# A change to a kernel

A Trainium2 kernel in raw Bass. Each change is traced through the code before it is run; then its result is given, and at the end why.

## The inputs

From the reference program:

~~~python
kernel_name = 'mk_flamingo_gated_d2_seqx_r8_3b3645'
~~~

The reference program's inputs, by name, type and shape:

~~~text
x: float32 [16, 100, 128]
ctx_1024: float32 [16, 1444, 128]
g_xattn: float32 [2]
g_ffn: float32 [2]
L0_xattn_ln_m_w: float32 [128]
L0_xattn_ln_m_b: float32 [128]
L0_xattn_ln_l_w: float32 [128]
L0_xattn_ln_l_b: float32 [128]
L0_xattn_Wq: float32 [128, 512]
L0_xattn_Wkv: float32 [128, 1024]
L0_xattn_Wout: float32 [512, 128]
L0_ffn_weight: float32 [128, 128]
L0_ffn_aux_weight1: float32 [128, 128]
L0_ffn_aux_weight2: float32 [128, 128]
L0_ffn_bias: float32 [128]
L1_xattn_Wq: float32 [1024, 128]
L1_xattn_Wk: float32 [1024, 128]
L1_xattn_Wv: float32 [1024, 128]
L1_xattn_Wo: float32 [128, 1024]
L1_xattn_bo: float32 [128]
L1_ffn_W_in: float32 [128, 128]
L1_ffn_in_norm_w: float32 [128]
L1_ffn_Wr: float32 [8, 128]
L1_ffn_expert_bias: float32 [8]
L1_ffn_Wg: float32 [8, 512, 128]
L1_ffn_Wu: float32 [8, 512, 128]
L1_ffn_Wd: float32 [8, 128, 512]
L1_ffn_enorm_w: float32 [8, 128]
L1_ffn_out_norm_w: float32 [128]
L1_ffn_W_out: float32 [128, 128]
~~~

## The kernel

This version passes the check below. Parts that the changes do not touch are left out, as marked.

~~~python
from contextlib import ExitStack
import concourse.bass as bass
from concourse import mybir
F32 = mybir.dt.float32
F16 = mybir.dt.float16
ALU = mybir.AluOpType
ACT = mybir.ActivationFunctionType
AX = mybir.AxisListType
P = 128
B, NQ, C = 16, 100, 128
NK = 1444
KT = (NK + P - 1) // P
KLAST = NK - (KT - 1) * P
CH = NK // 4
DH = 64
LN_EPS = 1e-5
RMS_EPS = 1.1920928955078125e-07
E, FF = 8, 512
FT = FF // P
WSCALE = 256.0
GROUP = 4
class Layer:
    def __init__(self, index, heads, with_latents):
        self.index = index
        self.heads = heads
        self.lat = with_latents
        self.T = (heads * NQ + P - 1) // P
        self.N = 2 * self.T
        self.KT = KT + (1 if with_latents else 0)
        self.groups = (self.KT + GROUP - 1) // GROUP
        self.qgroups = heads // GROUP
# ... lines 32 to 38 stand in the diff
            self.sched[n].append(("Z", 0 if 3 <= n < self.T + 3 else 1, (n - 3) % self.T))
            if n % self.T == 3 and n < self.N:
                self.sched[n].append(("O", 1 - n // self.T, n // self.T))
            if n < self.N:
                t, into = n % self.T, 1 - n // self.T
                if first_q <= t < first_q + self.qgroups:
                    self.sched[n].append(("Q", into, t - first_q))
# ... lines 46 to 51 left out
L0 = Layer(0, 8, True)
L1 = Layer(1, 16, False)
LOOPS = B // 2
class Count:
# ... lines 56 to 58 left out
    def at(self, layer, i, n, k=0):
        per = self.per[layer.index]
        return i * (per * layer.N) + (self.base[layer.index] + per * n + k)
def flamingo_kernel(nc, a):
    ctx = ExitStack()
    with ctx:
        def sb(name, shape, dt=F32):
            return ctx.enter_context(nc.sbuf_tensor(name, shape, dt))
        def sem(name):
            return ctx.enter_context(nc.semaphore(name))
        x = sb("x", [P, B + 1, C])
        xq = sb("xq", [P, B + 1, C])
        xqT = sb("xqT", [P, (B + 1) * NQ])
        tmp = sb("tmp", [P, B, C])
        raw = sb("raw", [P, 2, KT, C])
# ... lines 74 to 78 left out
        QW = L1.T * P
        QThi = sb("QThi", [P, 2, QW], F16)
        QTlo = sb("QTlo", [P, 2, QW], F16)
# ... lines 82 to 86 left out
        Amat = sb("Amat", [P, L0.heads + L1.heads, C])
        Mmat = sb("Mmat", [P, L0.heads + L1.heads, C])
        ident = sb("ident", [P, P])
        mx = sb("mx", [P, 2, 4])
        negm = sb("negm", [P, 2])
# ... lines 92 to 98 stand in the diff
        lnmw = sb("lnmw", [P, C])
        lnmb = sb("lnmb", [P, C])
        lnlw = sb("lnlw", [P, C])
        lnlb = sb("lnlb", [P, C])
        fbias = sb("fbias", [P, C])
        obias = sb("obias", [P, C])
        innw = sb("innw", [P, C])
        outnw = sb("outnw", [P, C])
        enw = sb("enw", [P, E, C])
        ebias = sb("ebias", [P, E])
        gin = sb("gin", [P, 4])
        gt = sb("gt", [P, 4])
        small = sb("small", [P, 8, B])
# ... lines 112 to 116 left out
        var_k = sb("var_k", [P, KT])
        minus_half = sb("minus_half", [P, B])
# ... lines 119 to 126 left out
        wraw = sb("wraw", [P, 48, C])
        wT = sb("wT", [P, 20, C])
        score = ctx.enter_context(nc.psum_tensor("score", [P, 4, 512], F32))
        turn = ctx.enter_context(nc.psum_tensor("turn", [P, 2, 512], F32))
        vbank = ctx.enter_context(nc.psum_tensor("vbank", [P, 512], F32))
        side = ctx.enter_context(nc.psum_tensor("side", [P, 512], F32))
        S = {n: sem(n) for n in """waited down_copied null_ready score_copied var_ready rstd_ready ms_ready coef_ready acc_ready act_ready ahi_ready alo_ready coef_step ctx_in0 ctx_in1 down_ready dve_chain
            exp_done ffn_biased ffn_tanh fold_done fold_ready gates_tanh glue_T_done
            glue_T_ready gu_ready h_hi h_split ident_ready logits_ready max_part moe_in0
            moe_in1 negm_ready normed out_in params_in piece_done piece_hi piece_ready
# ... lines 137 to 143 stand in the diff
        exp_c = Count(1, 1, credit=1)
        turned_c = Count(L0.groups, L1.groups, extra=1)
        pthi_c = Count(L0.groups, L1.groups, extra=1)
        ptlo_c = Count(L0.groups, L1.groups, extra=1, credit=2)
        rinv_c = Count(1, 1, extra=1, credit=1)
        v_c = Count(1, 1, extra=2, credit=1)
        z_c = Count(1, 1, extra=2, credit=1)
        class PieceCount:
# ... lines 152 to 160 left out
            def at(self, layer, i, m):
                done = sum(s[0] in self.kinds for s in (layer.flat + layer.tail)[:m])
                return i * self.loop[layer.index] + (self.start[layer.index] + self.pro[layer.index] + done)
        every = PieceCount("ZOQX")
        split = PieceCount("QX")
# ... lines 166 to 168 left out
        PREPARED = B + 1
        def prepared(layer, i, ahead, per=1):
            return i * (2 * per) + (PREPARED * layer.index + ahead + 1) * per
        def loaded(layer, i, ahead):
            if ahead % 2:
                return i * 32 + (LOOPS * layer.index + 1) * 32
# ... lines 175 to 199 stand in the diff
        @block.sync
# ... lines 201 to 220 stand in the diff
                sp.dma_start(wraw[:, at:at + n, :], src).then_inc(S["weights_in"], 16)
            for s, w in enumerate(("L0_ffn_weight", "L0_ffn_aux_weight1", "L0_ffn_aux_weight2",
# ... lines 223 to 239 stand in the diff
                        sp.wait_ge(S["values_done"], prepared(L, i, par))
                        sp.sem_inc(S["waited"], 1)
                        m = operands_complete(L, 1) if par else 0
                        sp.wait_ge(S["piece_done"], every.at(L, i, m))
                        sp.sem_inc(S["waited"], 1)
                        load(c[bass.ds(2 * i + 2 + par, 1), :, :].rearrange("a k c -> (a k) c"), par)
                sp.wait_ge(S["values_done"], prepared(L, LOOPS - 1, 0))
                sp.wait_ge(S["piece_done"], every.at(L, LOOPS - 1, 0))
                load(c[0], 0)
            def load_expert(ep, e):
                for at, src in ((0, a["L1_ffn_Wg"][bass.ds(e, 1)].rearrange("a (k p) d -> p (a k) d", p=P)),
# ... lines 251 to 253 left out
                    sp.dma_start(wraw[:, at:at + FT, :], src).then_inc(S[f"moe_in{ep}"], 16)
            sp.wait_ge(S["fold_done"], FOLDS)
            load_expert(0, 0)
            load_expert(1, 1)
            with sp.Fori(0, E // 2 - 1) as i:
                for ep in range(2):
                    sp.wait_ge(S["w_lo"], i * 6 + 3 * (ep + 1))
                    sp.sem_inc(S["waited"], 1)
                    load_expert(ep, 2 * i + 2 + ep)
            sp.wait_ge(S["w_lo"], 3 * (E - 1))
            load_expert(0, 0)
            sp.wait_ge(S["moe_in0"], 48 * (E // 2 + 1))
            sp.wait_ge(S["x_final"], 1)
            sp.dma_start(a["out"].rearrange("b q c -> q b c"), x[:NQ, 1:, :]).then_inc(S["out_in"], 16)
            sp.wait_ge(S["out_in"], 16)
# ... lines 269 to 286 stand in the diff
                last = nc.gpsimd.memset(iota8[:, e:e + 1], float(e - E))
            last.then_inc(S["zeros_ready"], 1)
            def prepare(L, i, ahead, bq):
                par = ahead % 2
                X = raw[:, par, :, :]
                done = prepared(L, i, ahead)
                if L.lat:
                    pool.wait_ge(S["stats_ready"], done)
                    nc.gpsimd.tensor_tensor(rstd_k[:, :], var_k[:, :], minus_half[:, 0:KT], ALU.pow).then_inc(S["scaled"], 1)
                    pool.wait_ge(S["scaled"], prepared(L, i, ahead, 3) - 2)
                    pool.sem_inc(S["waited"], 1)
# ... lines 298 to 301 left out
                    pool.wait_ge(S["scaled"], prepared(L, i, ahead, 3) - 1)
                    nc.gpsimd.tensor_tensor(X, X, lnmw[:, :].unsqueeze(1).to_broadcast([P, KT, C]),
                                            ALU.mult).then_inc(S["scaled"], 1)
                    pool.wait_ge(S["scaled"], prepared(L, i, ahead, 3))
                    nc.gpsimd.tensor_tensor(X, X, lnmb[:, :].unsqueeze(1).to_broadcast([P, KT, C]),
                                            ALU.add).then_inc(S["normed"], 1)
                    pool.wait_ge(S["normed"], done)
                pool.wait_ge(S["values_hi"], done)
                last = nc.gpsimd.tensor_tensor(Xlo[:, par, 0:KT, :], X, Xhi[:, par, 0:KT, :], ALU.subtract)
                if L.lat:
                    nc.gpsimd.tensor_tensor(Xlo[:NQ, par, KT, :],
                                            xq[:NQ, bass.ds(bq, 1), :].rearrange("p a c -> p (a c)"),
                                            Xhi[:NQ, par, KT, :], ALU.subtract)
                    last = nc.gpsimd.tensor_tensor(XTlo[:, par, LATC], xqT[:, bass.ds(bq * NQ, NQ)],
                                                   XThi[:, par, LATC], ALU.subtract)
                last.then_inc(S["values_done"], 1)
            def power(n):
                pool.wait_ge(S["var_ready"], n)
                nc.gpsimd.tensor_tensor(small[:NQ, 2, :], small[:NQ, 1, :], minus_half[:NQ, :],
                                        ALU.pow).then_inc(S["rstd_ready"], 1)
# ... lines 322 to 334 stand in the diff
                    prepare(L, i, 2, 2 * i + 2)
            power(5)
            power(6)
            with pool.Fori(0, E // 2) as i:
                for J in range(CHUNKS + 2):
                    for f in range(FT):
                        if J < CHUNKS:
                            u = J * FT + f
                            pool.wait_ge(S["ahi_ready"], i * UNITS + u + 1)
                            nc.gpsimd.tensor_tensor(alo[:, J % 2, f, :], actf[:, u % 2, :], ahi[:, J % 2, f, :],
                                                    ALU.subtract).then_inc(S["alo_ready"], 1)
                        if J >= 2 and f == 2:
                            d = J % 2
                            pool.wait_ge(S["ms_ready"], i * CHUNKS + J - 1)
                            nc.gpsimd.tensor_tensor(coef[:NQ, d, 1, :], coef[:NQ, d, 0, :], minus_half[:NQ, 0:GROUP],
                                                    ALU.pow).then_inc(S["coef_ready"], 1)
            power(7)
        @block.tensor
        def _(pe):
            mm, tr = nc.tensor.matmul, nc.tensor.transpose
# ... lines 355 to 366 stand in the diff
                last.then_inc(S["fold_ready"], 1)
            for s, m in enumerate((0, 3, 4)):
                tr(side[:, s * P:(s + 1) * P], Wsm[:, m, :], ident[:, :])
            tr(side[:, 3 * P:3 * P + E], Wsm[0:E, 5, :], ident[0:E, 0:E]).then_inc(S["small_ready"], 1)
            pe.wait_ge(S["small_done"], 1)
            mm(side[:, 0:P], Wsm[:, 1, :], WsmT[:, 0, :], start=True, stop=True).then_inc(S["small_ready"], 1)
            pe.wait_ge(S["small_done"], 2)
            mm(side[:, 0:P], Wf[:, 0, :], Wsm[:, 2, :], start=True, stop=True).then_inc(S["small_ready"], 1)
# ... lines 375 to 388 stand in the diff
                def piece(i, idx, kind, par, k, bq):
                    pe.wait_ge(S["piece_done"], idx)
                    if kind == "Q":
                        for s in range(GROUP):
                            last = mm(side[:, s * NQ:(s + 1) * NQ], Amat[:, A0 + k * GROUP + s, :],
                                      xqT[:, bass.ds(bq * NQ, NQ)] if i is not None else xqT[:, 0:NQ],
                                      start=True, stop=True)
                    elif kind == "X":
# ... lines 397 to 405 left out
                for m, (kind, par, k) in enumerate(L.prologue):
                    if kind == "X":
                        if L.lat:
                            pe.wait_ge(S["normed"], prepared(L, 0, 0))
                        else:
                            pe.wait_ge(S["ctx_in0"], loaded(L, 0, 0))
                    piece(None, every.prologue(L, m), kind, par, k, 0)
                def scores(i, n, c):
                    bp, t = n // L.T, n % L.T
                    if t == 0 and c == 0:
                        m = operands_complete(L, 1) if bp else 0
                        pe.wait_ge(S["piece_done"], every.at(L, i, m))
                        pe.wait_ge(S["values_done"], prepared(L, i, bp))
                    if c % 2 == 0:
                        pe.wait_ge(S["score_copied"], copied_c.at(L, i, n - 1, c // 2 + 1))
# ... lines 421 to 431 left out
                def turn_group(i, n, k):
                    pe.wait_ge(S["exp_done"], exp_c.at(L, i, n))
                    pe.wait_ge(S["pt_lo"], ptlo_c.at(L, i, n, k - 1))
# ... lines 435 to 438 left out
                    last.then_inc(S["turned"], 1)
                def values(i, n, kts):
                    q, vp = n % 2, (n - 2) // L.T % 2
                    if kts[0] == 0:
                        pe.wait_ge(S["z_scaled"], z_c.at(L, i, n))
                        pe.wait_ge(S["pt_lo"], ptlo_c.at(L, i, n))
# ... lines 445 to 451 left out
                def step(i, n, m):
                    cuts = [range(0, 4), range(4, 9), range(9, L.KT)]
                    early = L.early
                    for c in range(4):
# ... lines 456 to 459 left out
                        if c == 1:
                            pe.wait_ge(S["z_scaled"], z_c.at(L, i, n))
# ... lines 462 to 467 left out
                    for kind, par, k in L.sched[n][1:]:
                        m += 1
                        if kind == "X":
                            if L.lat:
                                pe.wait_ge(S["normed"], prepared(L, i, 2 - par))
                            else:
                                pe.wait_ge(S[f"ctx_in{par}"], loaded(L, i, 2 - par))
# ... lines 475 to 491 left out
            pe.wait_ge(S["glue_T_done"], 2 * GLUE)
            def token_matmul(weights):
                for k in range(GLUE):
# ... lines 495 to 498 left out
                    last.then_inc(S["token_mm"], 1)
            token_matmul(Wf[:, 1, :])
            glue_transposes(2)
            pe.wait_ge(S["glue_T_done"], 3 * GLUE)
            attention(L1)
            glue_transposes(3)
            pe.wait_ge(S["glue_T_done"], 4 * GLUE)
            token_matmul(WsmT[:, 1, :])
            glue_transposes(4)
            pe.wait_ge(S["glue_T_done"], 5 * GLUE)
# ... lines 509 to 556 left out
            glue_transposes(5)
            pe.wait_ge(S["glue_T_done"], 6 * GLUE)
            token_matmul(WsmT[:, 2, :])
        @block.scalar
        def _(act):
            fn = nc.scalar.activation
# ... lines 563 to 570 stand in the diff
                act.wait_ge(S["fold_ready"], n + 1)
                _, dst, scale, _ = group
                src = score[:, n % 4, :].rearrange("p (s c) -> p s c", c=P)
                fn(dst, src, ACT.Copy, scale=scale).then_inc(S["fold_done"], 1)
            act.wait_ge(S["small_ready"], 1)
            fn(WsmT[:, 0:3, :], side[:, 0:3 * P].rearrange("p (s c) -> p s c", c=P), ACT.Copy)
            fn(WsmT[:, 3, 0:E], side[:, 3 * P:3 * P + E], ACT.Copy).then_inc(S["small_done"], 1)
            for s in range(2):
                act.wait_ge(S["small_ready"], 2 + s)
                fn(Wf[:, s, :], side[:, 0:P], ACT.Copy).then_inc(S["small_done"], 1)
            def glue_copies(n):
                for k in range(GLUE):
                    act.wait_ge(S["glue_T_ready"], n * GLUE + k + 1)
# ... lines 584 to 589 stand in the diff
                    if kind == "Q":
                        fn(QThi[:, par, qcols(k)], side[:, 0:GROUP * NQ], ACT.Copy).then_inc(S["piece_hi"], 1)
                    else:
                        cols = slice(k * GROUP * P, (k + 1) * GROUP * P)
                        fn(XThi[:, par, cols], side[:, :], ACT.Copy).then_inc(S["piece_hi"], 1)
                def values_hi(i, ahead, bq):
                    par = ahead % 2
                    if L.lat:
                        act.wait_ge(S["normed"], prepared(L, i, ahead))
                        fn(Xhi[:NQ, par, KT, :], xq[:NQ, bass.ds(bq, 1), :].rearrange("p a c -> p (a c)"), ACT.Copy)
                        fn(XThi[:, par, LATC], xqT[:, bass.ds(bq * NQ, NQ)], ACT.Copy)
                    else:
                        act.wait_ge(S[f"ctx_in{par}"], loaded(L, i, ahead))
                    fn(Xhi[:, par, 0:KT, :], raw[:, par, :, :], ACT.Copy).then_inc(S["values_hi"], 1)
                act.wait_ge(S["zeros_ready"], 1)
# ... lines 605 to 608 left out
                def step(i, n, m):
                    def pt_hi(groups):
                        for k in groups:
                            act.wait_ge(S["turned"], turned_c.at(L, i, n, k + 1))
                            if k == 0:
                                act.wait_ge(S["v_ready"], v_c.at(L, i, n))
# ... lines 615 to 623 left out
                    if n < L.N:
                        p = n % 2
                        act.wait_ge(S["negm_ready"], negm_c.at(L, i, n, 1))
# ... lines 627 to 632 left out
                    if n <= L.N + 1:
                        act.wait_ge(S["v_ready"], v_c.at(L, i, n, 1))
                        act.wait_ge(S["rinv_ready"], rinv_c.at(L, i, n))
                        fn(Zs[:, n % 2, :], vbank[:, 0:C], ACT.Copy, scale=rinv[:, n % 2:n % 2 + 1]).then_inc(S["z_scaled"], 1)
                    if n < L.N and n % L.T == L.values_at:
                        ahead = n // L.T + 1
# ... lines 639 to 656 left out
            act.wait_ge(S["glue_T_done"], 5 * GLUE)
            fn(hThi[:, 0:B * NQ], xqT[:, 0:B * NQ], ACT.Copy).then_inc(S["h_hi"], 1)
            act.wait_ge(S["route_ready"], 1)
            fn(route[:NQ, 5, :], route[:NQ, 4, :], ACT.Exp).then_inc(S["route_exp"], 1)
            def weights_hi(ep, k, value):
                act.wait_ge(S["w_turned"], value)
                fn(wThi[:, ep, k, :], side[:, :], ACT.Copy, scale=WSCALE).then_inc(S["w_hi"], 1)
            for k in range(3):
                weights_hi(0, k, k + 1)
            with act.Fori(0, E // 2) as i:
                for J in range(CHUNKS + 2):
                    for f in range(FT):
                        if J < CHUNKS:
                            u = J * FT + f
                            act.wait_ge(S["gu_ready"], i * UNITS + u + 1)
                            fn(sil[:, u % 2, :], score[:, (u % 2) * 2, 0:4 * NQ], ACT.Silu,
                               scale=1.0 / WSCALE).then_inc(S["sil_ready"], 1)
                        if J >= 2 and f < 2:
                            D = J - 2
# ... lines 676 to 681 left out
                            for s in (2 * f, 2 * f + 1):
                                last = fn(sqs[:NQ, D % 2, s, :], dsb[:NQ, D % 2, s, :], ACT.Square,
                                          scale=1.0 / WSCALE ** 2, accum_out=ssq[:NQ, D % 2, s:s + 1])
# ... lines 685 to 691 left out
        def _(dve):
            v = nc.vector
            chain, norms = [0], [0]
            def link(ins):
                chain[0] += 1
                ins.then_inc(S["dve_chain"], 1)
                dve.wait_ge(S["dve_chain"], chain[0])
            dve.sem_inc(S["pt_lo"], 2)
            dve.sem_inc(S["score_copied"], 2)
# ... lines 701 to 724 stand in the diff
            v.memset(PThi[:, 0, :], 0.0)
            v.memset(PTlo[:, 0, :], 0.0)
            v.memset(ZT[:, 1, :], 0.0)
            v.memset(Zs[:, :, :], 0.0)
# ... lines 729 to 760 stand in the diff
                        v.tensor_tensor(QTlo[:, par, qcols(k)], side[:, 0:GROUP * NQ], QThi[:, par, qcols(k)],
                                        ALU.subtract).then_inc(S["piece_done"], 1)
                    else:
# ... lines 764 to 771 stand in the diff
                    out = prob[:, n % 2, cols]
                    if len(banks.shape) == 3:
                        out = out.rearrange("p (b c) -> p b c", b=2)
                    return v.tensor_scalar(out, banks, 1.0, None, ALU.mult, ALU.max, accum_out=mx[:, n % 2, part:part + 1])
                def pt_lo(i, n, k):
                    dve.wait_ge(S["pt_hi"], pthi_c.at(L, i, n, k + 1))
                    w = min(GROUP, L.KT - k * GROUP) * P
                    out = slice(k * GROUP * P, k * GROUP * P + w)
                    v.tensor_tensor(PTlo[:, (n - 1) % 2, out], turn[:, (n * L.groups + k) % 2, 0:w],
# ... lines 781 to 786 stand in the diff
                    _, par, k = L.sched[n][0]
                    dve.wait_ge(S["piece_ready"], every.at(L, i, m) + 1)
                    v.tensor_copy(ZT[:, par, k * P:(k + 1) * P], side[:, 0:P]).then_inc(S["piece_done"], 1)
                    if n <= L.N:
                        pt_lo(i, n, 0)
                    if n < L.N:
                        dve.wait_ge(S["score_ready"], score_c.at(L, i, n, 2))
                        last = copy_max(n, score[:, 2:4, 0:CH], slice(2 * CH, NK), 1)
# ... lines 795 to 797 left out
                        dve.wait_ge(S["score_copied"], copied_c.at(L, i, n, 2))
                        v.reduce_max(negm[:, p:p + 1], mx[:, p, 0:L.maxes], AX.X, negate=True).then_inc(S["negm_ready"], 1)
# ... lines 800 to 802 left out
                    for kind, par, k in L.sched[n][1:]:
# ... lines 804 to 806 left out
                        else:
                            dve.wait_ge(S["piece_ready"], every.at(L, i, m) + 1)
                            xb = x[:NQ, bass.ds(2 * i + k, 1), :].rearrange("p a c -> p (a c)")
                            v.tensor_tensor(xb, side[:NQ, 0:C], xb, ALU.add).then_inc(S["piece_done"], 1)
                    if n <= L.N:
                        dve.wait_ge(S["z_scaled"], z_c.at(L, i, n))
                        dve.wait_ge(S["exp_done"], exp_c.at(L, i, n))
                        src = lsum[:, q, 0:1]
                        if L.sums > 1:
                            v.tensor_tensor(lall[:, q:q + 1], lsum[:, q, 0:1], lsum[:, q, 1:2], ALU.add).then_inc(S["sum_ready"], 1)
                            dve.wait_ge(S["sum_ready"], i * L.N + (n + 1))
                            src = lall[:, q:q + 1]
# ... lines 819 to 826 stand in the diff
                    for n in range(L.N):
                        m = step(i, n, m)
                for n in range(L.N, L.N + 3):
                    m = step(LOOPS - 1, n, m)
# ... lines 831 to 859 stand in the diff
            st = [small[:NQ, k, :] for k in range(8)]
            def each(s):
                return s.unsqueeze(2).to_broadcast([NQ, B, E])
            io = iota8[:NQ, :].unsqueeze(1).to_broadcast([NQ, B, E])
            dve.wait_ge(S["logits_ready"], 1)
            link(v.tensor_copy(R[0], vbank[:NQ, 0:B * E].rearrange("p (b e) -> p b e", e=E)))
            link(v.tensor_tensor(R[1], R[0], ebias[:NQ, :].unsqueeze(1).to_broadcast([NQ, B, E]), ALU.add))
# ... lines 867 to 886 left out
            def weights_lo(ep, k, value):
                dve.wait_ge(S["w_hi"], value)
                v.scalar_tensor_tensor(out=wTlo[:, ep, k, :], in0=side[:, :], scalar=WSCALE, in1=wThi[:, ep, k, :],
                                       op0=ALU.mult, op1=ALU.subtract).then_inc(S["w_lo"], 1)
            for k in range(3):
                weights_lo(0, k, k + 1)
            with dve.Fori(0, E // 2) as i:
                for J in range(CHUNKS + 3):
                    for f in range(FT):
                        if J < CHUNKS:
# ... lines 897 to 899 left out
                            v.tensor_tensor(actf[:, u % 2, :], score[:, (u % 2) * 2 + 1, 0:4 * NQ], sil[:, u % 2, :],
                                            ALU.mult).then_inc(S["act_ready"], 1)
# ... lines 902 to 905 left out
                        if J >= 3:
# ... lines 907 to 910 left out
                            if f == 0:
                                dve.wait_ge(S["coef_ready"], i * CHUNKS + D + 1)
                                gate = route[:NQ, 0, :].rearrange("p (b e) -> p b e", e=E)[:, j * 4:(j + 1) * 4, bass.ds(e, 1)]
                                v.scalar_tensor_tensor(out=coef[:NQ, d, 2, :].unsqueeze(2),
                                                       in0=coef[:NQ, d, 1, :].unsqueeze(2), scalar=1.0 / WSCALE ** 2,
                                                       in1=gate, op0=ALU.mult, op1=ALU.mult).then_inc(S["coef_step"], 1)
# ... lines 917 to 920 left out
                            if f == 3:
                                last.then_inc(S["coef_step"], 1)
                                dve.wait_ge(S["coef_step"], base + 2)
                                v.tensor_tensor(tmp[:NQ, j * 4:(j + 1) * 4, :], tmp[:NQ, j * 4:(j + 1) * 4, :],
                                                term[:NQ, d, :, :], ALU.add).then_inc(S["acc_ready"], 1)
                        if 2 <= J < CHUNKS + 2 and f == 1:
                            dve.wait_ge(S["sq_ready"], i * CHUNKS + J - 1)
                            v.tensor_scalar(coef[:NQ, J % 2, 0, :], ssq[:NQ, J % 2, :], 1.0 / C, RMS_EPS, ALU.mult,
                                            ALU.add).then_inc(S["ms_ready"], 1)
                    if J < CHUNKS and J % 4 < 3:
# ... lines 931 to 939 stand in the diff
                last = v.scalar_tensor_tensor(out=xk, in0=score[:NQ, k, :].rearrange("p (s c) -> p s c", c=C),
                                              scalar=gt[:NQ, 3:4], in1=xk, op0=ALU.mult, op1=ALU.add)
            last.then_inc(S["x_final"], 1)
_INS = ['x', 'ctx_1024', 'g_xattn', 'g_ffn', 'L0_xattn_ln_m_w', 'L0_xattn_ln_m_b', 'L0_xattn_ln_l_w',
        'L0_xattn_ln_l_b', 'L0_xattn_Wq', 'L0_xattn_Wkv', 'L0_xattn_Wout', 'L0_ffn_weight', 'L0_ffn_aux_weight1',
        'L0_ffn_aux_weight2', 'L0_ffn_bias', 'L1_xattn_Wq', 'L1_xattn_Wk', 'L1_xattn_Wv', 'L1_xattn_Wo',
        'L1_xattn_bo', 'L1_ffn_W_in', 'L1_ffn_in_norm_w', 'L1_ffn_Wr', 'L1_ffn_expert_bias', 'L1_ffn_Wg',
# ... lines 947 to 959 left out
    for i, (shape, dtype) in enumerate(_OUTS):
# ... lines 961 to 965 left out
~~~

## The check

Each version is built for the chip and then run in the instruction-level simulator with its race detector on. The run must end, and the outputs must be finite and agree with the reference within bounds. A version can fail by a data race, a semaphore race, a deadlock, NaN or inf, wrong values, a read of memory that it has not written, or a refusal by the build. The simulator fills memory that was never written with NaN and refuses most reads of bytes that still belong to an earlier tile.

## Change 1, to the kernel above

~~~diff
--- before.py
+++ after.py
@@ -32,7 +32,7 @@
         self.early = 3
         self.maxes = 3 if with_latents else 2
         self.sums = 2 if with_latents else 1
-        self.values_at = 3 if with_latents else 2
+        self.values_at = 4 if with_latents else 2
         first_q, first_x = (1, 4) if with_latents else (4, 8)
         self.sched = [[] for _ in range(self.N + 3)]
         for n in range(self.N + 3):
@@ -92,7 +92,8 @@
         lsum = sb("lsum", [P, 2, 4])
         lall = sb("lall", [P, 2])
         rinv = sb("rinv", [P, 2])
-        stat6 = sb("stat6", [P, KT, 6])
+        stat6 = sb("stat6", [P, B, 6])
+        mvx = sb("mvx", [P, B, 2])
         mv = sb("mv", [P, KT, 2])
         rstd_k = sb("rstd_k", [P, KT])
         nmean_k = sb("nmean_k", [P, KT])
@@ -137,7 +138,7 @@
             pt_hi pt_lo rinv_ready route_exp route_ready scaled score_ready sil_ready
             small_done small_ready sq_ready stat_step stats_ready sum_ready token_mm
             turned v_ready values_done values_hi w_hi w_lo w_turned weights_in x_final
-            x_in xq_ready z_scaled zeros_ready""".split()}
+            x_in first_weights_in norm_params_in pad_ready xq_ready z_scaled zeros_ready""".split()}
         score_c = Count(2, 2)
         copied_c = Count(2, 2, credit=2)
         negm_c = Count(1, 1)
@@ -175,25 +176,30 @@
             return i * 32 + ((LOOPS + 1) * layer.index + ahead // 2 + 1) * 32
         GLUE = B // GROUP
         CHUNKS, UNITS = 8, 8 * FT
-        PARAMS, WEIGHTS = 12, 13
+        NORM_PARAMS, PARAMS = 6, 6
+        FIRST_WEIGHTS, WEIGHTS = 3, 10
         def half(block, h):
             return block[(h % 2) * DH:(h % 2 + 1) * DH, :]
         def fold_groups():
             def turns(src, dst):
                 return (0, wT[:, dst:dst + 4, :], 1.0, [(wraw[:, src + s, :], None) for s in range(4)])
-            out = [turns(0, 0), turns(4, 4), turns(8, 8), turns(40, 12), turns(44, 16)]
+            out = [turns(0, 0), turns(4, 4), turns(8, 8)]
             for L, lq, lk, lv, lo in ((L0, (wT, 0), (wT, 4), (wT, 8), (wraw, 12)),
                                       (L1, (wraw, 16), (wraw, 24), (wraw, 32), (wT, 12))):
                 first = L0.heads * L.index
-                for dst, l, r, need, scale in ((Amat, lq, lk, 2, DH ** -0.5),
-                                               (Mmat, lv, lo, 5, gt[:, L.index:L.index + 1])):
+                if L is L1:
+                    out += [turns(40, 12), turns(44, 16)]
+                turned = len(out)
+                for dst, l, r, scale in ((Amat, lq, lk, DH ** -0.5),
+                                               (Mmat, lv, lo, gt[:, L.index:L.index + 1])):
                     for h0 in [g * 8 + par for g in range(L.heads // 8) for par in range(2)]:
-                        out.append((need, dst[:, first + h0:first + h0 + 7:2, :], scale,
+                        out.append((turned, dst[:, first + h0:first + h0 + 7:2, :], scale,
                                     [(half(l[0][:, l[1] + h // 2, :], h), half(r[0][:, r[1] + h // 2, :], h))
                                      for h in range(h0, h0 + 8, 2)]))
             return out
         FOLD = fold_groups()
         FOLDS = len(FOLD)
+        FIRST_FOLDS = 3 + 2 * L0.heads // GROUP
         def qcols(k):
             return slice(k * GROUP * NQ, (k + 1) * GROUP * NQ)
         block = ctx.enter_context(nc.Block())
@@ -201,20 +207,25 @@
         def _(sp):
             def row(v):
                 return v.rearrange("(a c) -> a c", a=1)
+            def small_param(dst, src, done):
+                sp.dma_start(dst, row(a[src]).to_broadcast([P, dst.shape[1]])).then_inc(S[done], 16)
+            def load(src, par):
+                full = src[0:(KT - 1) * P, :].rearrange("(t p) c -> p t c", p=P)
+                sp.dma_start(raw[:, par, 0:KT - 1, :], full).then_inc(S[f"ctx_in{par}"], 16)
+                sp.dma_start(raw[:KLAST, par, KT - 1, :], src[(KT - 1) * P:NK, :]).then_inc(S[f"ctx_in{par}"], 16)
             sp.dma_start(x[:NQ, 1:, :], a["x"].rearrange("b q c -> q b c")).then_inc(S["x_in"], 16)
-            for dst, src in ((lnlw, "L0_xattn_ln_l_w"), (lnlb, "L0_xattn_ln_l_b"), (lnmw, "L0_xattn_ln_m_w"),
-                             (lnmb, "L0_xattn_ln_m_b"), (fbias, "L0_ffn_bias"), (obias, "L1_xattn_bo"),
-                             (innw, "L1_ffn_in_norm_w"), (outnw, "L1_ffn_out_norm_w"),
-                             (ebias, "L1_ffn_expert_bias")):
-                sp.dma_start(dst[:, :], row(a[src]).to_broadcast([P, dst.shape[1]])).then_inc(S["params_in"], 16)
-            sp.dma_start(gin[:, 0:2], row(a["g_xattn"]).to_broadcast([P, 2])).then_inc(S["params_in"], 16)
-            sp.dma_start(gin[:, 2:4], row(a["g_ffn"]).to_broadcast([P, 2])).then_inc(S["params_in"], 16)
-            sp.dma_start(enw[:, :, :], a["L1_ffn_enorm_w"].rearrange("(a e) d -> a e d", a=1)
-                         .to_broadcast([P, E, C])).then_inc(S["params_in"], 16)
+            sp.wait_ge(S["pad_ready"], 1)
+            load(a["ctx_1024"][0], 0)
             for at, n, src in ((0, 4, a["L0_xattn_Wq"].rearrange("c (k e) -> c k e", e=P)),
                                (4, 8, a["L0_xattn_Wkv"].rearrange("c (k e) -> c k e", e=P)),
-                               (12, 4, a["L0_xattn_Wout"].rearrange("(k e) c -> e k c", e=P)),
-                               (16, 8, a["L1_xattn_Wq"].rearrange("(k e) c -> e k c", e=P)),
+                               (12, 4, a["L0_xattn_Wout"].rearrange("(k e) c -> e k c", e=P))):
+                sp.dma_start(wraw[:, at:at + n, :], src).then_inc(S["first_weights_in"], 16)
+            small_param(gin[:, 0:2], "g_xattn", "norm_params_in")
+            small_param(gin[:, 2:4], "g_ffn", "norm_params_in")
+            for dst, src in ((lnmw, "L0_xattn_ln_m_w"), (lnmb, "L0_xattn_ln_m_b"),
+                             (lnlw, "L0_xattn_ln_l_w"), (lnlb, "L0_xattn_ln_l_b")):
+                small_param(dst[:, :], src, "norm_params_in")
+            for at, n, src in ((16, 8, a["L1_xattn_Wq"].rearrange("(k e) c -> e k c", e=P)),
                                (24, 8, a["L1_xattn_Wk"].rearrange("(k e) c -> e k c", e=P)),
                                (32, 8, a["L1_xattn_Wv"].rearrange("(k e) c -> e k c", e=P)),
                                (40, 8, a["L1_xattn_Wo"].rearrange("c (k e) -> c k e", e=P))):
@@ -223,17 +234,17 @@
                                    "L1_ffn_W_in", "L1_ffn_W_out")):
                 sp.dma_start(Wsm[:, s, :], a[w]).then_inc(S["weights_in"], 16)
             sp.dma_start(Wsm[0:E, 5, :], a["L1_ffn_Wr"]).then_inc(S["weights_in"], 16)
-            def load(src, par):
-                full = src[0:(KT - 1) * P, :].rearrange("(t p) c -> p t c", p=P)
-                sp.dma_start(raw[:, par, 0:KT - 1, :], full).then_inc(S[f"ctx_in{par}"], 16)
-                sp.dma_start(raw[:KLAST, par, KT - 1, :], src[(KT - 1) * P:NK, :]).then_inc(S[f"ctx_in{par}"], 16)
+            for dst, src in ((fbias, "L0_ffn_bias"), (obias, "L1_xattn_bo"), (innw, "L1_ffn_in_norm_w"),
+                             (outnw, "L1_ffn_out_norm_w"), (ebias, "L1_ffn_expert_bias")):
+                small_param(dst[:, :], src, "params_in")
+            sp.dma_start(enw[:, :, :], a["L1_ffn_enorm_w"].rearrange("(a e) d -> a e d", a=1)
+                         .to_broadcast([P, E, C])).then_inc(S["params_in"], 16)
             c = a["ctx_1024"]
-            sp.wait_ge(S["zeros_ready"], 1)
             for L in (L0, L1):
                 if L is L1:
                     sp.wait_ge(S["values_done"], prepared(L0, LOOPS - 1, 2))
                     sp.wait_ge(S["piece_done"], every.at(L0, LOOPS - 1, len(L0.flat + L0.tail)))
-                load(c[0], 0)
+                    load(c[0], 0)
                 load(c[1], 1)
                 with sp.Fori(0, LOOPS - 1) as i:
                     for par in range(2):
@@ -269,18 +280,19 @@
         @block.gpsimd
         def _(pool):
             pool.sem_inc(S["alo_ready"], 1)
+            nc.gpsimd.memset(raw[:, :, KT - 1, :], 0.0).then_inc(S["pad_ready"], 1)
             nc.gpsimd.memset(ident[:, :], 0.0).then_inc(S["ident_ready"], 1)
             pool.wait_ge(S["ident_ready"], 1)
             nc.gpsimd.affine_select(out=ident[:, :], in_=ident[:, :], compare_op=ALU.not_equal, fill=1.0, base=0,
                                     pattern=[[-1, P]], channel_multiplier=1).then_inc(S["ident_ready"], 1)
+            nc.gpsimd.memset(minus_half[:, :], -0.5)
             for par in range(2):
-                nc.gpsimd.memset(raw[:, par, KT - 1, :], 0.0)
                 nc.gpsimd.memset(Xhi[:, par, KT, :], 0.0)
                 nc.gpsimd.memset(Xlo[:, par, KT, :], 0.0)
                 nc.gpsimd.memset(prob[:, par, NK:KW], 0.0)
-                nc.gpsimd.memset(QThi[:, par, :], 0.0)
-                nc.gpsimd.memset(QTlo[:, par, :], 0.0)
-            nc.gpsimd.memset(minus_half[:, :], -0.5)
+                for L in (L0, L1):
+                    nc.gpsimd.memset(QThi[:, par, L.heads * NQ:L.T * P], 0.0)
+                    nc.gpsimd.memset(QTlo[:, par, L.heads * NQ:L.T * P], 0.0)
             nc.gpsimd.memset(xq[:, B, :], 0.0)
             nc.gpsimd.memset(xqT[:, B * NQ:], 0.0)
             for e in range(E):
@@ -322,13 +334,11 @@
             pool.wait_ge(S["zeros_ready"], 1)
             power(1)
             power(2)
-            pool.wait_ge(S["params_in"], 16 * PARAMS)
+            pool.wait_ge(S["norm_params_in"], 16 * NORM_PARAMS)
             for L in (L0, L1):
                 if L is L1:
                     power(3)
                     power(4)
-                if L.lat:
-                    pool.wait_ge(S["glue_T_done"], GLUE)
                 prepare(L, 0, 0, 0)
                 with pool.Fori(0, LOOPS) as i:
                     prepare(L, i, 1, 2 * i + 1)
@@ -355,12 +365,15 @@
             pe.sem_inc(S["v_ready"], 1)
             pe.sem_inc(S["down_ready"], 2)
             pe.wait_ge(S["ident_ready"], 2)
-            pe.wait_ge(S["weights_in"], 16 * WEIGHTS)
+            pe.wait_ge(S["first_weights_in"], 16 * FIRST_WEIGHTS)
             for n, group in enumerate(FOLD):
+                if n == FIRST_FOLDS:
+                    pe.wait_ge(S["weights_in"], 16 * WEIGHTS)
                 if n >= 4:
                     pe.wait_ge(S["fold_done"], n - 3)
                 needs, _, _, members = group
-                pe.wait_ge(S["fold_done"], needs)
+                if needs:
+                    pe.wait_ge(S["fold_done"], needs)
                 for s, (l, r) in enumerate(members):
                     o = score[:, n % 4, s * P:(s + 1) * P]
                     last = tr(o, l, ident[:, :]) if r is None else mm(o, l, r, start=True, stop=True)
@@ -375,14 +388,14 @@
             pe.wait_ge(S["small_done"], 3)
             def glue_transposes(n):
                 for k in range(GLUE):
-                    pe.wait_ge(S["xq_ready"], n + 1)
+                    pe.wait_ge(S["xq_ready"], n * GLUE + k + 1)
                     for s in range(GROUP):
                         b = k * GROUP + s
                         last = tr(score[:, k, s * NQ:(s + 1) * NQ], xq[:NQ, b, :], ident[:NQ, :NQ])
                     last.then_inc(S["glue_T_ready"], 1)
             pe.wait_ge(S["fold_done"], FOLDS)
+            glue_transposes(0)
             pe.wait_ge(S["null_ready"], 1)
-            glue_transposes(0)
             pe.wait_ge(S["glue_T_done"], GLUE)
             def attention(L):
                 A0 = 0 if L.lat else L0.heads
@@ -563,8 +576,7 @@
             act.sem_inc(S["exp_done"], 1)
             act.sem_inc(S["z_scaled"], 1)
             act.sem_inc(S["down_copied"], 2)
-            act.wait_ge(S["null_ready"], 1)
-            act.wait_ge(S["params_in"], 16 * PARAMS)
+            act.wait_ge(S["norm_params_in"], 16 * NORM_PARAMS)
             fn(gt[:, :], gin[:, :], ACT.Tanh).then_inc(S["gates_tanh"], 1)
             act.wait_ge(S["gates_tanh"], 1)
             for n, group in enumerate(FOLD):
@@ -584,6 +596,7 @@
                     fn(xqT[:, qcols(k)], score[:, k, 0:GROUP * NQ], ACT.Copy).then_inc(S["glue_T_done"], 1)
             glue_copies(0)
             act.wait_ge(S["glue_T_done"], GLUE)
+            act.wait_ge(S["null_ready"], 1)
             def attention(L):
                 def split_hi(kind, par, k, value):
                     act.wait_ge(S["piece_ready"], value)
@@ -701,24 +714,89 @@
             dve.sem_inc(S["rinv_ready"], 1)
             dve.sem_inc(S["act_ready"], 2)
             dve.sem_inc(S["acc_ready"], 2)
-            def wide(stat):
-                return stat.unsqueeze(2).to_broadcast([NQ, B, C])
             def over(vec):
                 return vec.unsqueeze(1).to_broadcast([NQ, B, C])
-            def norm(src, dst, eps, mean=True, ready=None):
-                s0, s1, s2 = (small[:NQ, k, :] for k in range(3))
-                if mean:
-                    link(v.reduce_sum(s0, src, AX.X))
-                    link(v.tensor_scalar(s1, s0, 1.0 / C, None, ALU.mult))
-                    link(v.tensor_tensor(dst, src, wide(s1), ALU.subtract))
-                    src = dst
-                link(v.tensor_tensor(tmp[:NQ, :, :], src, src, ALU.mult))
-                link(v.reduce_sum(s0, tmp[:NQ, :, :], AX.X))
-                v.tensor_scalar(s1, s0, 1.0 / C, eps, ALU.mult, ALU.add).then_inc(S["var_ready"], 1)
+            s1, s2, s3, s4 = (small[:NQ, k, :] for k in (1, 2, 3, 4))
+            mean, var = mvx[:NQ, :, 0], mvx[:NQ, :, 1]
+            def norm_stats(src, before):
+                for k in range(GLUE):
+                    before(k)
+                    for b in range(k * GROUP, (k + 1) * GROUP):
+                        last = v.bn_stats(stat6[:NQ, b, :], src(b))
+                link(last)
+                for b in range(B):
+                    last = v.bn_aggr(mvx[:NQ, b, :], stat6[:NQ, b, :])
+                link(last)
+            def ask_power(ins):
+                ins.then_inc(S["var_ready"], 1)
                 norms[0] += 1
+            def apply(src, scale, weight=None):
+                for k in range(GLUE):
+                    for b in range(k * GROUP, (k + 1) * GROUP):
+                        if weight is None:
+                            last = v.tensor_scalar(xq[:NQ, b, :], src(b), mvx[:NQ, b, 0:1], scale[:, b:b + 1],
+                                                   ALU.subtract, ALU.mult)
+                        else:
+                            last = v.scalar_tensor_tensor(out=xq[:NQ, b, :], in0=src(b), scalar=scale[:, b:b + 1],
+                                                          in1=weight[:NQ, :], op0=ALU.mult, op1=ALU.mult)
+                    last.then_inc(S["xq_ready"], 1)
+            def layer_norm(src, before=lambda k: None):
+                norm_stats(src, before)
+                ask_power(v.tensor_scalar(s1, var, LN_EPS, None, ALU.add))
                 dve.wait_ge(S["rstd_ready"], norms[0])
-                last = v.tensor_tensor(dst, src, wide(s2), ALU.mult)
-                link(last) if ready is None else last.then_inc(ready, 1)
+                apply(src, s2)
+            def rms_norm(src, weight, before=lambda k: None):
+                norm_stats(src, before)
+                link(v.tensor_tensor(s3, mean, mean, ALU.mult))
+                ask_power(v.scalar_tensor_tensor(out=s1, in0=var, scalar=RMS_EPS, in1=s3, op0=ALU.add, op1=ALU.add))
+                dve.wait_ge(S["rstd_ready"], norms[0])
+                apply(src, s2, weight)
+            def row_stats(L, i, ahead, quarter):
+                par, each = ahead % 2, KT // 4
+                if quarter == 0:
+                    dve.wait_ge(S[f"ctx_in{par}"], loaded(L, i, ahead))
+                for t in range(quarter * each, (quarter + 1) * each):
+                    last = v.bn_stats(stat6[:, t, :], raw[:, par, t, :])
+                if quarter == 3:
+                    last.then_inc(S["stat_step"], 1)
+            def stats(L, i, ahead):
+                done = prepared(L, i, ahead)
+                dve.wait_ge(S["stat_step"], prepared(L, i, ahead, 2) - 1)
+                dve.sem_inc(S["waited"], 1)
+                for t in range(KT):
+                    last = v.bn_aggr(mv[:, t, :], stat6[:, t, :])
+                last.then_inc(S["stat_step"], 1)
+                dve.wait_ge(S["stat_step"], prepared(L, i, ahead, 2))
+                if True:
+                    dve.wait_ge(S["normed"], done - 1)
+                v.tensor_scalar(nmean_k[:, :], mv[:, :, 0], -1.0, None, ALU.mult)
+                v.tensor_scalar(var_k[:, :], mv[:, :, 1], LN_EPS, None, ALU.add).then_inc(S["stats_ready"], 1)
+            xv = x[:NQ, 1:, :]
+            def latents(b):
+                return x[:NQ, b + 1, :]
+            dve.wait_ge(S["x_in"], 16)
+            norm_stats(latents, lambda k: None)
+            ask_power(v.tensor_scalar(s1, var, LN_EPS, None, ALU.add))
+            for quarter in range(4):
+                row_stats(L0, 0, 0, quarter)
+            dve.wait_ge(S["rstd_ready"], 1)
+            link(v.tensor_copy(s4, s2))
+            link(v.tensor_tensor(s3, var, s4, ALU.mult))
+            link(v.tensor_tensor(s3, s3, s4, ALU.mult))
+            ask_power(v.tensor_scalar(s1, s3, LN_EPS, None, ALU.add))
+            stats(L0, 0, 0)
+            dve.wait_ge(S["rstd_ready"], 2)
+            link(v.tensor_tensor(s3, s2, s4, ALU.mult))
+            dve.wait_ge(S["norm_params_in"], 16 * NORM_PARAMS)
+            for b in range(B):
+                last = v.tensor_scalar(xq[:NQ, b, :], latents(b), mvx[:NQ, b, 0:1], s3[:, b:b + 1],
+                                       ALU.subtract, ALU.mult)
+            link(last)
+            for k in range(GLUE):
+                part = xq[:NQ, k * GROUP:(k + 1) * GROUP, :]
+                wk, bk = (w[:NQ, :].unsqueeze(1).to_broadcast([NQ, GROUP, C]) for w in (lnlw, lnlb))
+                link(v.tensor_tensor(part, part, wk, ALU.mult))
+                v.tensor_tensor(part, part, bk, ALU.add).then_inc(S["xq_ready"], 1)
             v.memset(prob[:, 1, 0:NK], 0.0)
             v.memset(Xhi[:, 1, 0:KT, :], 0.0)
             v.memset(Xlo[:, 1, 0:KT, :], 0.0)
@@ -729,32 +807,11 @@
             v.memset(x[:, 0, :], 0.0)
             v.memset(rinv[:, :], 1.0)
             v.memset(lsum[:, :, :], 1.0).then_inc(S["null_ready"], 1)
-            xv, xn = x[:NQ, 1:, :], xq[:NQ, 0:B, :]
             dve.wait_ge(S["zeros_ready"], 1)
-            dve.wait_ge(S["x_in"], 16)
-            norm(xv, xn, LN_EPS)
-            norm(xn, xn, LN_EPS)
             dve.wait_ge(S["params_in"], 16 * PARAMS)
-            link(v.tensor_tensor(xn, xn, over(lnlw[:NQ, :]), ALU.mult))
-            v.tensor_tensor(xn, xn, over(lnlb[:NQ, :]), ALU.add).then_inc(S["xq_ready"], 1)
             dve.wait_ge(S["gates_tanh"], 1)
             link(v.tensor_scalar(obias[:, :], obias[:, :], gt[:, 1:2], None, ALU.mult))
             def attention(L):
-                def stats(i, ahead):
-                    par, done = ahead % 2, prepared(L, i, ahead)
-                    dve.wait_ge(S[f"ctx_in{par}"], loaded(L, i, ahead))
-                    for t in range(KT):
-                        last = v.bn_stats(stat6[:, t, :], raw[:, par, t, :])
-                    last.then_inc(S["stat_step"], 1)
-                    dve.wait_ge(S["stat_step"], prepared(L, i, ahead, 2) - 1)
-                    dve.sem_inc(S["waited"], 1)
-                    for t in range(KT):
-                        last = v.bn_aggr(mv[:, t, :], stat6[:, t, :])
-                    last.then_inc(S["stat_step"], 1)
-                    dve.wait_ge(S["stat_step"], prepared(L, i, ahead, 2))
-                    dve.wait_ge(S["normed"], done - 1)
-                    v.tensor_scalar(nmean_k[:, :], mv[:, :, 0], -1.0, None, ALU.mult)
-                    v.tensor_scalar(var_k[:, :], mv[:, :, 1], LN_EPS, None, ALU.add).then_inc(S["stats_ready"], 1)
                 def split_lo(kind, par, k, value):
                     dve.wait_ge(S["piece_hi"], value)
                     if kind == "Q":
@@ -764,8 +821,6 @@
                         cols = slice(k * GROUP * P, (k + 1) * GROUP * P)
                         v.tensor_tensor(XTlo[:, par, cols], side[:, :], XThi[:, par, cols],
                                         ALU.subtract).then_inc(S["piece_done"], 1)
-                if L.lat:
-                    stats(0, 0)
                 for m, (kind, par, k) in enumerate(L.prologue):
                     split_lo(kind, par, k, split.prologue(L, m) + 1)
                 def copy_max(n, banks, cols, part):
@@ -781,6 +836,10 @@
                                     PThi[:, (n - 1) % 2, out], ALU.subtract).then_inc(S["pt_lo"], 1)
                 def step(i, n, m):
                     p, q = n % 2, (n - 1) % 2
+                    if L.lat and n < L.N and n % L.T < 2:
+                        row_stats(L, i, n // L.T + 1, 2 * (n % L.T))
+                    if L.lat and n < L.N and n % L.T == 2:
+                        stats(L, i, n // L.T + 1)
                     if n < L.N:
                         dve.wait_ge(S["score_ready"], score_c.at(L, i, n, 1))
                         copy_max(n, score[:, 0:2, 0:CH], slice(0, 2 * CH), 0).then_inc(S["score_copied"], 1)
@@ -819,8 +878,8 @@
                         v.reciprocal(rinv[:, q:q + 1], src).then_inc(S["rinv_ready"], 1)
                         for k in range(L.early, L.groups):
                             pt_lo(i, n, k)
-                    if L.lat and n < L.N and n % L.T == 0:
-                        stats(i, n // L.T + 1)
+                    if L.lat and n < L.N and n % L.T < 2:
+                        row_stats(L, i, n // L.T + 1, 2 * (n % L.T) + 1)
                     return m + 1
                 with dve.Fori(0, LOOPS) as i:
                     m = 0
@@ -831,29 +890,25 @@
             attention(L0)
             dve.wait_ge(S["piece_done"], every.at(L0, LOOPS - 1, len(L0.flat + L0.tail)))
             dve.wait_ge(S["values_done"], prepared(L0, LOOPS - 1, 2))
-            norm(xv, xn, LN_EPS, ready=S["xq_ready"])
+            layer_norm(latents)
             for k in range(GLUE):
                 part = tmp[:NQ, k * GROUP:(k + 1) * GROUP, :]
                 dve.wait_ge(S["token_mm"], k + 1)
                 ps = score[:NQ, k, :].rearrange("p (s c) -> p s c", c=C)
                 v.tensor_tensor(part, ps, fbias[:NQ, :].unsqueeze(1).to_broadcast([NQ, GROUP, C]),
                                 ALU.add).then_inc(S["ffn_biased"], 1)
-            for k in range(GLUE):
+            def ffn_out(k):
                 part = tmp[:NQ, k * GROUP:(k + 1) * GROUP, :]
                 xk = xv[:, k * GROUP:(k + 1) * GROUP, :]
                 dve.wait_ge(S["ffn_tanh"], k + 1)
                 link(v.scalar_tensor_tensor(out=xk, in0=part, scalar=gt[:NQ, 2:3], in1=xk, op0=ALU.mult, op1=ALU.add))
-            norm(xv, xn, LN_EPS, ready=S["xq_ready"])
+            layer_norm(latents, ffn_out)
             link(v.tensor_tensor(xv, xv, over(obias[:NQ, :]), ALU.add))
             attention(L1)
             dve.wait_ge(S["piece_done"], every.at(L1, LOOPS - 1, len(L1.flat + L1.tail)))
-            norm(xv, xn, LN_EPS, ready=S["xq_ready"])
-            for k in range(GLUE):
-                dve.wait_ge(S["token_mm"], GLUE + k + 1)
-                link(v.tensor_copy(xq[:NQ, k * GROUP:(k + 1) * GROUP, :],
-                                   score[:NQ, k, :].rearrange("p (s c) -> p s c", c=C)))
-            norm(xn, xn, RMS_EPS, mean=False)
-            v.tensor_tensor(xn, xn, over(innw[:NQ, :]), ALU.mult).then_inc(S["xq_ready"], 1)
+            layer_norm(latents)
+            rms_norm(lambda b: score[:NQ, b // GROUP, b % GROUP * C:(b % GROUP + 1) * C], innw,
+                     lambda k: dve.wait_ge(S["token_mm"], GLUE + k + 1))
             dve.wait_ge(S["h_hi"], 1)
             v.tensor_tensor(hTlo[:, 0:B * NQ], xqT[:, 0:B * NQ], hThi[:, 0:B * NQ], ALU.subtract).then_inc(S["h_split"], 1)
             R = [route[:NQ, k, :].rearrange("p (b e) -> p b e", e=E) for k in range(8)]
@@ -931,9 +986,7 @@
                         ep, k = J // 4, J % 4
                         weights_lo(1 - ep, k, i * 6 + 3 * (ep + 1) + k + 1)
             dve.wait_ge(S["acc_ready"], E // 2 * CHUNKS + 2)
-            link(v.tensor_copy(xn, tmp[:NQ, :, :]))
-            norm(xn, xn, RMS_EPS, mean=False)
-            v.tensor_tensor(xn, xn, over(outnw[:NQ, :]), ALU.mult).then_inc(S["xq_ready"], 1)
+            rms_norm(lambda b: tmp[:NQ, b, :], outnw)
             for k in range(GLUE):
                 dve.wait_ge(S["token_mm"], 2 * GLUE + k + 1)
                 xk = xv[:, k * GROUP:(k + 1) * GROUP, :]
~~~

### Trace

1. Hunks in order.
- `values_at` 3→4 for L0: ACT `values_hi` runs one step later.
- `stat6` grows to [P,16,6]; `mvx` [P,16,2] is new.
- New semaphores `first_weights_in`, `norm_params_in`, `pad_ready`.
- Constants 6/6/3/10; fold order, `needs`, `FIRST_FOLDS`.
- SP: load order; first `ctx` load behind `pad_ready`; the `zeros_ready` wait goes.
- Pool: pad memset first; `QThi`/`QTlo` zeroed only in pad columns; the `glue_T_done` wait goes.
- PE: split weight waits; `xq_ready` counted per group; `null_ready` wait after glue 0.
- ACT: `null_ready` wait moves behind `glue_copies(0)`.
- DVE: `norm` replaced by `norm_stats`/`apply`/`layer_norm`/`rms_norm`; `stats` split into `row_stats` and `stats`; null memsets come later; `rms_norm` reads `score` directly.

2. DMA counts. `first_weights_in`: Wq, Wkv, Wout = 3. `norm_params_in`: 2 + 4 = 6. `weights_in`: 4 + 5 + 1 = 10. `params_in`: 5 + 1 = 6. Every wait asks for the full sum. `ctx_in0` still gets one load before each layer's loop, and `loaded(L0,0,0)` = 32 matches its two DMAs.

3. Folds. n = 0..2 turn `wraw` 0..11; `turned` = 3; L0 adds 2 Amat and 2 Mmat groups (n = 3..6), reading `wT` 0..11 and `wraw` 12..15, all first weights. `FIRST_FOLDS` = 3 + 16//4 = 7, so `weights_in` is awaited before `turns(40, 12)`. `turned` = 9 for n = 9..16, which needs only folds 0..8, already issued. Bank n % 4 is guarded by `fold_done >= n - 3`. `gt` follows `norm_params_in`, which covers `gin`. No cycle arises.

4. Pad of `raw`. The memset increments `pad_ready`, SP waits, and both first loads follow. DVE reads rows 36..127 of tile 11 after `ctx_in0 >= 32`, hence after the memset. The dropped `zeros_ready` wait protected only `raw` among SP's targets.

5. Are unwritten `QThi` columns read? L0: T = 7, width 896; Q pieces k = 0,1 write 0:800, the memset covers 800:896. L1: T = 13, width 1664; k = 0..3 write 0:1600, the memset covers 1600:1664. The score matmul lines are left out; within those widths every column has a writer. ACT and DVE wait on `zeros_ready` before their Q writes.

6. Pool's removed `glue_T_done` wait. `prepare` reads `xq`, `xqT`, `XThi` only after `pool.wait_ge(S["values_hi"], done)`. ACT increments `values_hi` after `act.wait_ge(S["glue_T_done"], GLUE)` and `null_ready`. That chain also orders Pool's `Xlo[:, 1]` write behind DVE's memset. ACT and PE touch no null buffer before their moved waits: folds, `side`, `score`, `xqT` 0:1600.

7. DVE opening. `norm_stats` links after `bn_stats` and after `bn_aggr`, so `row_stats` overwrites `stat6` after the aggregate has read it. `stat_step`: quarter 3 gives 1, `prepared(L0,0,0,2) - 1` = 1; the aggregate gives 2. `s4 = r1`, `s3 = var·r1²`, `r2 = (s3+eps)^-0.5`, output (x−m)·r1·r2: the double layer norm, since the first output has mean 0. `s1` is rewritten after `rstd_ready >= 1`, `s2` after `var_ready >= 2` with the copy linked, `s3` after `rstd_ready >= 2`. Pool runs `power(1)`, `power(2)`, then waits `stats_ready >= 1`, which DVE gives without needing `power(2)`. `var_ready` totals 2 + 3 + 2 = 7 against `power(1..7)`.

8. `xq_ready`. Six producers give 4 each: 1..4 opening, then 5..8, 9..12, 13..16, 17..20, 21..24. `n * GLUE + k + 1` for n = 0..5 spans 1..24, group for group.

9. Loop statistics, T = 7. Steps 0,1 run quarters 0..3 (3 tiles each) for ahead = 1, step 2 runs `stats`; steps 7,8,9 do so for ahead = 2. i = 0: `ctx_in1 >= 32` from `load(c[1], 1)`; step 7 needs `ctx_in0 >= 64`, whose load waits only on values and pieces that precede iteration 0's first step. i = 3: `ctx_in1 >= 128`, loaded after iteration 2's X pieces. i = 7, step 7: `ctx_in0 >= 288`, the ninth load, the one after SP's loop. `stat_step` at i = 0, ahead = 1: 3 then 4, in sequence. Pool normalises `raw` in place only after `stats_ready`, behind all four quarters. `normed` depends on DVE step 2 and is needed by PE and ACT at step 4; `values_done` is needed at step 7. Moving `values_hi` later only widens its distance from the old batch's readers (t = 0,1). Nothing blocks.

10. `rms_norm` on PSUM. var + mean² + eps is the mean square. `scalar_tensor_tensor` has one PSUM tensor input, legal by the Trainium skill, PSUM — Partial Sum Buffer, which allows VectorE one. Does PE write a bank DVE still reads? `glue_transposes(4)` writes bank k after `xq_ready >= 17 + k`, given by the last `apply` of bank k; DVE is then on bank k+1. `bn_stats` on bank k follows `token_mm >= 5 + k`. The two pointer scalars in `apply` are both fp32 in SBUF.

11. `apply` has no link, and it now reads `x` itself, whereas the old `norm` last read `xv` in a linked subtract. What follows each call? After the first `layer_norm`, `ffn_out` writes `xk` behind `ffn_tanh`, downstream of `ffn_biased`, `token_mm`, `glue_T_done >= 8` and all `xq_ready`. `mvx` is covered likewise. After the third, `token_mm` waits intervene. After the second:
`layer_norm(latents, ffn_out)`
`link(v.tensor_tensor(xv, xv, over(obias[:NQ, :]), ALU.add))`
The sixteen `tensor_scalar` reads of `x[:NQ, b+1, :]` increment `xq_ready` (9..12), on which only PE waits. The next DVE instruction writes all of `x[:NQ, 1:, :]`; its `link` waits after it, not before. DVE's last wait, `rstd_ready >= 4`, precedes the reads. The Trainium skill, VectorE: DVE Perf Modes, says an instruction that is not held starts before earlier ones finish; both start in quadrant 0 of SBUF, so nothing holds it. That page measures read-after-write only; on write-after-read the Trainium skill does not say. No semaphore orders this write behind those reads.

12. Weighing. Counts, coverage, arithmetic, banks and waits close in steps 2 to 10. One pair stays open on every schedule: the `obias` add overwriting `x` directly behind the `apply` reads on the same engine, between L0's feed-forward and `attention(L1)`. Values would probably survive, as the write reaches batch 15 last, so the outcome rests on the detector treating queue order as no ordering. The forecast is a data race there; a pass follows if same-engine write-after-read is accepted.

Verdict before the run: it fails with a data race (chance of passing: 40 in 100).

### Result

The version failed with a data race.

~~~text
RaceCondition: Single-core race (core 0)
WRITE(x) without proper synchronization with prior op READ(x) which is DVE instruction #1949, but this WRITE is only synchronized with DVE instructions through #1948.
Prior Instruction I-8427 : DVE TensorScalarPtr wait:S[rstd_ready]>=4 out=[dt.float32@xq_set:[[2176, 100], [1, 128]]] in=[dt.float32@x_set+128:[[2176, 100], [1, 128]], dt.float32@mvx_set:[[32, 100], [1, 1]], dt.float32@small_set+32:[[128, 100], [1, 1]]] op0=AluOpType.subtract reverse0=False op1=AluOpType.mult reverse1=False apply_transpose=False is_tensor_scalar_addr=False is_scalar_tensor_tensor=False is_tensor_tensor_scan=False negate_second_output=False 
Current Instruction I-8443 : DVE TensorTensor out=[dt.float32@x_set+128:[[2176, 100], [1, 2048]]] in=[dt.float32@x_set+128:[[2176, 100], [1, 2048]], dt.float32@obias_set:[[128, 100], [0, 16], [1, 128]]] op=AluOpType.add  update:S[dve_chain]++1
~~~

## Trying a fix

Step 11 found it: READ(x) #1949 (I-8427) is the second `layer_norm`'s first `apply` read, and WRITE(x) I-8443 the `obias` add, synchronized only through #1948. The add needs a wait for `xq_ready` 12, its three calls' total; later `apply` calls have such waits.

~~~diff
--- before.py
+++ after.py
@@ -904,4 +904,5 @@
                 link(v.scalar_tensor_tensor(out=xk, in0=part, scalar=gt[:NQ, 2:3], in1=xk, op0=ALU.mult, op1=ALU.add))
             layer_norm(latents, ffn_out)
+            dve.wait_ge(S["xq_ready"], 3 * GLUE)
             link(v.tensor_tensor(xv, xv, over(obias[:NQ, :]), ALU.add))
             attention(L1)
~~~

The opening and two `layer_norm` calls give `xq_ready` 4 + 4 + 4 = 12, all from earlier DVE instructions, so the wait cannot deadlock and covers all sixteen reads. Later increments are issued after it, so the count is not ambiguous. The remaining risk is a second fault hidden behind this one, in `attention(L1)` or the RMS norms; their printed waits look complete, so a pass is likely. Chance of passing: 86 in 100.

The patched version passed the check.

The run confirms the added wait; the patched version was not run on a chip. It cures the fault: the last counted increment sits on the sixteenth read. It gives up only the add's overlap with those reads. In the cause, "its three calls' total" is false: the first 4 come from the opening loop, not from a call of `apply`. The later "such waits" are on `token_mm` or `h_hi`. No other printed place needs mending.

## Why change 1 failed

The rule that decides comes from the message: for the detector, a DVE write to bytes that an earlier DVE instruction reads needs a wait or an explicit drain, and queue order does not count. Before the change, a `dve_chain` wait after the subtract, the last reader of `xv`, protected the `obias` add.

Harm on a chip is not settled: the Trainium skill, VectorE: DVE Perf Modes, measures stale data for read-after-write between consecutive DVE instructions.

The trace in hindsight. Step 11 decided it. The result settles step 12's doubt: the detector refuses this same-engine write-after-read without a wait. "Values would probably survive" was not tested by either run.

Step 10 is loose: `var + mean² + eps` is the mean square plus `RMS_EPS`, not the mean square itself. Step 9's "loaded after iteration 2's X pieces" rested on the left-out `operands_complete`. Step 5 rested on left-out score matmul lines, and step 11's `ffn_tanh` chain on left-out ACT lines. The trace named no second fault, and the patched version showed none.

To carry over. When a change drops a `link` or makes a helper's last instructions read a buffer directly, check the instructions that follow on the same engine: before one writes that buffer, the engine itself must have waited on an increment by the last read or by a later compute instruction of that engine, or on one that follows from such an increment, or have made an explicit drain.
